# A change to a kernel

A Trainium2 kernel in raw Bass. Each change is traced through the code before it is run; then its result is given, and at the end why.

## The inputs

From the reference program:

~~~python
kernel_name = 'mk_macaron_d1_jaxref_r8_b0f5b7'
~~~

The reference program's inputs, by name, type and shape:

~~~text
L0_attn_x: float32 [16, 256, 128]
L0_attn_W_attn: float32 [128, 384]
L0_attn_b_attn: float32 [384]
L0_attn_W_proj: float32 [128, 128]
L0_attn_b_proj: float32 [128]
L0_ffn_Wg: float32 [16, 128]
L0_ffn_bg: float32 [16]
L0_ffn_Wgu: float32 [16, 128, 256]
L0_ffn_bgu: float32 [16, 256]
L0_ffn_Wd: float32 [16, 128, 128]
L0_ffn_bd: float32 [16, 128]
~~~

## The kernel

This version passes the check below. Parts that the changes do not touch are left out, as marked.

~~~python
from contextlib import ExitStack
import numpy as np
import concourse.bass as bass
from concourse import mybir
F32 = mybir.dt.float32
F32R = mybir.dt.float32r
BF16 = mybir.dt.bfloat16
I32 = mybir.dt.int32
U32 = mybir.dt.uint32
ALU = mybir.AluOpType
ACT = mybir.ActivationFunctionType
AX = mybir.AxisListType
P = 128
B, T, C = 16, 256, 128
N = B * T
NT = N // P
QUAD = 4
# ... lines 18 to 24 stand in the diff
TSIDE = NT // SIDES
REGION = N // SIDES + P
TILES = TSIDE * TOPK + E
TABW = 2 * TILES
LAST = C - 1
UNROLL = 8
DUOS = UNROLL // 2
TURNS = TILES // UNROLL
PAIRS = TILES // 2
ALPHA, LIMIT, EPS = 1.702, 7.0, 1e-5
ROUND = 1.5 * 2.0 ** 23
EW = 2 * F + C
WB = EW + C
NEG = -1e30
NEG_BELOW = 1e8
H, D = 16, 8
SCALE = D ** -0.5
GRP = 4
QT = T // P
HALF = P // 2
PARTS = HALF // D
QUARTER = P // 4
MAXP = 2
SLOTS = 4
# ... lines 49 to 56 stand in the diff
    "ranks": (25, 33, 41, 49, 53, 59),
# ... lines 58 to 64 stand in the diff
K_Z, K_MQ, K_MK = 338, 466, 594
K_SEL = K_MK + 2 * P
K_EW = K_SEL + 2 * P
K_W = K_EW + E
def shape_constants():
    p = np.arange(P)
    k = np.zeros((P, K_W), np.float32)
    k[:, K_ID:K_ID + P] = np.eye(P)
    k[:, K_TRI:K_TRI + P] = p[:, None] < p[None, :]
    k[:, K_E:K_E + E] = np.arange(E)
    k[:, K_EW:K_EW + E] = np.arange(E) * WB
    for g in range(SIDES):
        k[:, K_BASE + g * E:K_BASE + (g + 1) * E] = P + (g * E + np.arange(E)) * REGION
    k[:, K_ROW] = p
# ... lines 79 to 97 left out
    def wait(self, value=None):
# ... lines 99 to 106 left out
def build_block(nc, x, w_g, g_last, w_gu, up_last, w_d, b_d, attn_last, b_proj, w_attn, w_proj, konst, out):
    ctx = ExitStack()
    with ctx:
# ... lines 110 to 113 left out
        banks = ctx.enter_context(nc.psum_tensor("banks", [P, 8, 512], F32))
        bank = [banks[:, i, :] for i in range(8)]
# ... lines 116 to 135 left out
        vz = by_token[:, 0:SLOTS * QT * GRP * VW].rearrange("p (a w) -> p a w", w=VW)
# ... lines 137 to 143 left out
        lg = sb("lg", [P, NQ, QUAD, E])
# ... lines 145 to 149 left out
        macc = sb("macc", [P, NQ + SIDES, E], BF16)
        msum = sb("msum", [P, NQ, E])
        gap = sb("gap", [P, NT])
        rank = sb("rank", [P, NQ, QUAD, E])
        rsel = sb("rsel", [P, NQ, QUAD * TOPK, E])
# ... lines 155 to 180 left out
        masked = by_token[:, SLOTS * QT * GRP * VW:SLOTS * QT * GRP * VW + 3 * GRP * P]
# ... lines 182 to 200 left out
        pT = sb("pT", [P, 2, 3 * GRP * P])
# ... lines 202 to 212 left out
        def merged(f, q):
            return f == 1 and q < MERGED
        def rows_of(f, q):
            at = NT * C + q * QUAD * C if f == 0 else SLOTS * QT * GRP * VW + 3 * GRP * P + q * QUAD * C
# ... lines 217 to 239 left out
        def reads_until(n):
            return sum(at <= n for step in ("logits", "ranks") for at in ROUTED[step]) + 2 * (n >= TABLE_COUNTS) + (n >= TABLE_SUMS)
# ... lines 242 to 245 left out
        s_x = [sem(f"s_x{i}") for i in range(NQ)]
# ... lines 247 to 258 left out
        s_rank = sem("s_rank")
# ... lines 260 to 280 left out
        s_got = [sem(f"s_got{i}") for i in range(NQ)]
# ... lines 282 to 285 left out
        s_read = sem("s_read")
# ... lines 287 to 354 left out
        def _(sp):
            sp.dma_start(xr[:, 0:QUAD, :], x_t[:, 0:QUAD, :]).then_inc(s_x[0], 16)
            sp.dma_start(kc[:, 0:K_Z], konst[:, 0:K_Z]).then_inc(s_const, 16)
            for q in range(1, NQ):
# ... lines 359 to 382 left out
            def load(p, t, k, rows):
                beyond_first(sp, s_xTp, p * PAIRS + (t * DUOS + (k + 1 - DUOS)))
                for i in range(tiles_in(t, k)):
                    u = 2 * k + i
                    sp.dma_start(xt[:, u, :], rows_dram[bass.ds(rows[k % 2 * 2 + i], P), :]).then_inc(s_xt[u], 16)
            def load_turn(p, t):
                for k in range(DUOS):
                    if k % 2 == 0:
                        rows = registers(nc, sp, tab[0:1, p % SIDES, bass.ds(t * UNROLL + (TILES + 2 * k), 4)], SIDES * E * REGION)
                    load(p, t, k, rows)
# ... lines 393 to 420 left out
            for q in range(NQ):
                sp.wait_ge(s_comb, q + 1)
                sp.dma_start(out_t[:, QUAD * q:QUAD * q + QUAD, :], xr[:, QUAD * q:QUAD * q + QUAD, :]).then_inc(s_out, 16)
            sp.wait_ge(s_out, 16 * NQ)
        @block.gpsimd
        def _(pool):
# ... lines 427 to 478 left out
            def root(f, group, lo, hi):
                pool.wait_ge(s_veps, f * len(GROUPS) + group + 1)
                ts = slice(lo * QUAD, hi * QUAD)
                nc.gpsimd.tensor_tensor(rstd[:, ts], veps[:, ts], neghalf[:, ts], ALU.pow).then_inc(s_rstd, 1)
                if f == 1 and lo < MERGED:
                    pool.wait_ge(s_rstd, len(GROUPS) + group + 1)
                    nc.gpsimd.tensor_tensor(shift[:, ts], less[:, ts], rstd[:, ts], ALU.mult).then_inc(s_moved, 1)
            def scatter(f, those, paces=None):
                for j in those:
                    q, c = j // (QUAD * TOPK), j
                    if j % (QUAD * TOPK) == 0:
                        pool.wait_ge(s_pos, f * NQ + q + 1)
# ... lines 491 to 497 left out
            for f in range(2):
                if f == 0:
                    for group, (lo, hi) in enumerate(GROUPS[:-1]):
                        root(0, group, lo, hi)
                    scatter(0, range(0, 3))
                    root(0, len(GROUPS) - 1, *GROUPS[-1])
                    by_router = [pace for q in range(1, NQ) for pace in [(s_logit, q + 1)] * 2 + [(s_rank, q + 1)] * 3]
# ... lines 505 to 525 left out
                    def in_units(*units):
                        return [(a_max, min(low_parts_in(n), B * GRP)) for n in units]
                    for x in range(1, B // 2):
                        later, latest = x + 1 < B // 2, x + 2 < B // 2
# ... lines 530 to 551 left out
                        if later:
                            root_of_pair(x + 1)
                        if latest:
                            gather_pair(x + 2, every[3:4], of_units)
                            if x > 1:
                                root(1, x - 2, *GROUPS_2[x - 2])
                            gather_pair(x + 2, every[4:8], of_units)
                        elif later:
                            scatter(1, range(3, 4), in_units(u + 4))
                            root(1, x - 2, *GROUPS_2[x - 2])
                            scatter(1, range(4, 12), in_units(u + 4, u + 5, u + 5, u + 6, u + 6, u + 6, u + 7, u + 7))
                        else:
                            scatter(1, range(14, 19), in_units(u + 2, u + 2, u + 3, u + 3, u + 4))
                            root(1, x - 2, *GROUPS_2[x - 2])
# ... lines 566 to 572 stand in the diff
                    scatter(1, of_quads(6, 8))
                    for q in range(NQ):
                        if q % QSIDE == 0:
                            stored(SIDES + q // QSIDE)
                        paces = [(s_y, 3 * PAIRS + 4 + (q * QUAD * TOPK + j) * 2 // 3) for j in range(QUAD * TOPK)] if q < QSIDE else None
                        gather(q, last_results[:, q * QUAD * TOPK:(q + 1) * QUAD * TOPK, :], s_got[q], range(QUAD * TOPK), paces)
        def attention_scalar(act, normalise_rows, router):
            def evac_xT(x, at=7):
                act.wait_ge(a_Tp, x + 1)
                nc.scalar.activation(xaT[:, :], bank[at][:, :], ACT.Identity).then_inc(a_xT, 1)
            def high(which, x, at=7):
                act.wait_ge(a_made[which], x + 1)
                beyond_first(act, a_spread[which], x * 48)
                nc.scalar.activation(parts[which][:, 0, :], bank[at][:, :], ACT.Identity).then_inc(a_high[which], 1)
            def evac_v(x, half, at=7):
                act.wait_ge(a_v, x + 1)
                to = vz_pairs[:, half * 4 * QT * GRP:(half + 1) * 4 * QT * GRP, 0:3:2, 0:D]
# ... lines 590 to 600 left out
            def evac_sums(b):
                act.wait_ge(a_pv, (b + 1) * GRP)
# ... lines 603 to 607 left out
            def first_pair(p, t, k):
# ... lines 609 to 621 left out
            def unit(t, s):
# ... lines 623 to 636 left out
                if steps.normalise is not None:
                    normalise(steps.normalise)
# ... lines 639 to 642 left out
                router(t, s)
            def normalise(x):
                act.wait_ge(a_moved, x - 1)
                act.wait_ge(a_Tp, x)
                for i in range(QUAD):
                    last = nc.scalar.activation(xa[:, i, 0:LAST], xr[:, x * QUAD + i, 0:LAST], ACT.Identity, bias=a_shift[:, i:i + 1], scale=a_rs[:, i:i + 1])
                last.then_inc(a_xn, 1)
            def units():
                evac_max(0, 0)
                attention_units(unit)
                evac_sums(B - 1)
                evac_y_channels(B - 1)
            return first_pair, units
        @block.scalar
        def _(act):
            act.dma_start(wg[:, :], w_g).then_inc(s_const, 16)
            act.dma_start(wg_last[:, :], g_last.partition_broadcast(P)).then_inc(s_const, 16)
            def evac_xn(f, q):
                act.wait_ge(s_xnTp, f * NQ + q + 1)
                if merged(f, q):
                    act.wait_ge(s_logit, f * NQ + q)
                elif q >= 2:
                    act.wait_ge(s_logit, f * NQ + q - 1)
                nc.scalar.activation(xnT_of(f, q), turn_bank(f, q), ACT.Identity).then_inc(s_xnT, 1)
            def normalise_rows(t, s):
                q = routed(t * UNITS + s, "rows")
# ... lines 669 to 673 left out
            def router(t, s):
                q = routed(t * UNITS + s, "rows")
                if q is not None:
                    evac_xn(1, q)
            for f in range(2):
                if f == 0:
                    first_pair, units = attention_scalar(act, normalise_rows, router)
                else:
                    units()
                def weigh_tokens():
                    act.wait_ge(s_mask, (f + 1) * NQ)
                    nc.scalar.activation(wts[:, 0, :], gap[:, :], ACT.Sigmoid).then_inc(s_wts, 1)
                    nc.scalar.activation(wts[:, 1, :], gap[:, :], ACT.Sigmoid, scale=-1.0).then_inc(s_wts, 1)
# ... lines 687 to 696 stand in the diff
                    weigh_tokens()
                if f == 0:
                    act.wait_ge(s_wexp, 64)
                    act.wait_ge(s_fixed, 4)
                held = {}
                def copy_weights(p, t, k):
                    if isinstance(t, int) and (t, k) == (0, 0):
                        act.wait_ge(s_tab, 32 * (p + 1))
                    key = (p, t if isinstance(t, int) else str(t), k // 2)
                    if key not in held:
                        held[key] = registers(nc, act, tab[0:1, p % SIDES, bass.ds(t * UNROLL + k // 2 * 4, 4)], (E - 1) * WB)
                    beyond_first(act, s_y, p * PAIRS + (t * DUOS + (k + 1 - DUOS)))
                    for i in range(tiles_in(t, k)):
                        last = nc.scalar.activation(w_tile[:, 2 * k + i, :], w_all[:, bass.ds(held[key][k % 2 * 2 + i], EW)], ACT.Identity)
                    last.then_inc(s_w, 1)
                def evac_x(p, t, k):
                    act.wait_ge(s_xTp, p * PAIRS + (t * DUOS + (k + 1)))
                    rows = tiles_in(t, k) * P
                    nc.scalar.activation(xT[:, k % 2, 0:rows], bank[k % 2][:, 0:rows], ACT.Identity).then_inc(s_xT, 1)
                def sigmoid(p, t, k):
                    act.wait_ge(s_gu, p * PAIRS + (t * DUOS + (k + 1)))
                    rows = tiles_in(t, k) * P
                    nc.scalar.activation(sig[:, k % 2, :, :].rearrange("p n f -> p (n f)")[:, 0:rows], bank[2 + k % 2][:, 0:rows],
                                         ACT.Sigmoid, scale=ALPHA).then_inc(s_sig, 1)
                def store(p, t, k):
                    act.wait_ge(s_ysb[k], p * TURNS + (t + 1))
                    n = tiles_in(t, k)
                    act.dma_start(results_t[p % SIDES][:, bass.ds(t * UNROLL + 2 * k, n), :], ysb[:, k, 0:n, :]).then_inc(s_store[k], 16)
# ... lines 725 to 731 stand in the diff
                ch.wait()
                ch.mark(nc.vector.memset(spare[:, :], 0.0))
            def stats(x):
                dve.wait_ge(a_comb, x + 1)
                ch.mark(nc.vector.memset(spare[:, :], 0.0))
                for i in range(QUAD):
                    ch.mark(nc.vector.bn_stats(a_st6[:, i, :], row(x, i)))
                settle()
                for i in range(QUAD):
                    ch.mark(nc.vector.bn_aggr(a_mv[:, i, :], a_st6[:, i, :]))
                ch.wait()
                nc.vector.tensor_scalar(a_less[:, :], a_mv[:, :, 0], -1.0, None, ALU.mult)
                nc.vector.tensor_scalar(a_ve[:, :], a_mv[:, :, 1], EPS, None, ALU.add).then_inc(a_veps, 1)
            def normalise(x):
                dve.wait_ge(a_rstd, x + 1)
                beyond_first(dve, a_Tp, x)
                if isinstance(x, int) and x == 0:
                    nc.vector.memset(xa[:, :, LAST:C], 1.0)
                for i in range(QUAD):
                    last = nc.vector.tensor_scalar(xa[:, i, 0:LAST], row(x, i)[:, 0:LAST], a_mv[:, i, 0:1], a_rs[:, i:i + 1], ALU.subtract, ALU.mult)
                last.then_inc(a_xn, 1)
# ... lines 753 to 761 left out
            def late_max(t, s):
# ... lines 763 to 765 left out
                for g in range(GRP):
                    row_max(n, g, 1)
            def early_max(t, s):
                n = t * UNITS + s
                dve.wait_ge(a_s, n + 1)
                for g in range(GRP):
                    row_max(n, g, 0)
                dve.wait_ge(a_read, (n + 1) * QT * GRP)
# ... lines 774 to 782 left out
            def add_attention(b):
                dve.wait_ge(a_proj, b + 2)
                rows = xs[:, bass.ds((b + 1) * QT, QT), :].rearrange("p n c -> p (n c)")
                nc.vector.tensor_tensor(rows, bank[7][:, 0:QT * C], rows, ALU.add).then_inc(a_x2, 1)
# ... lines 787 to 793 left out
            def first_pair(p, t, k):
                if p == 0 and t == 0:
                    if k == 0:
                        in_tiles(0)
                    if k == 2:
                        in_tiles(1)
                if p != 1:
                    return
                if (t, k) == (TURNS - 2, 1):
                    stats(0)
                if (t, k) == (TURNS - 2, 2):
                    normalise(0)
# ... lines 806 to 809 left out
                if (t, k) == (TURNS, 0):
                    stats(1)
                if (t, k) == (TURNS, 1):
                    normalise(1)
            def unit(t, s):
# ... lines 815 to 818 left out
                router(t, s, True)
                if steps.q is not None:
                    split_rest(0, steps.q)
                if steps.k is not None:
                    split_rest(1, steps.k)
                if steps.divide is not None:
                    divide(steps.divide)
                if steps.scores_next:
                    early_max(*after(t, s, 2))
                if steps.add is not None:
                    add_attention(steps.add)
                if steps.combine is not None:
                    stats(steps.combine)
                router(t, s, False)
            def units():
                for s in range(2):
# ... lines 835 to 841 stand in the diff
        def _(dve):
            ch = Chain(dve, s_vec)
            def setup():
                dve.wait_ge(s_const, 48)
                nc.vector.tensor_copy(tri[:, :], kc[:, K_TRI:K_TRI + P]).then_inc(s_setup, 1)
                ch.mark(nc.vector.memset(ones[:, :], 1.0))
                nc.vector.tensor_tensor(wg[0:LAST, :], wg[0:LAST, :], wg_last[0:LAST, :], ALU.subtract).then_inc(s_setup, 1)
                ch.mark(nc.vector.tensor_copy(utri[:, :], kc[0:E, K_U:K_U + 2 * E]))
                ch.mark(nc.vector.memset(macc[:, :, :], 0.0))
            for f in range(2):
                def stats(q):
                    if f == 0:
                        dve.wait_ge(s_x[q], 16)
                    else:
                        dve.wait_ge(a_x2, 2 * q + 3)
                    for t in range(QUAD * q, QUAD * q + QUAD):
                        ch.mark(nc.vector.bn_stats(st6[:, t, :], xr[:, t, :]))
                    ch.wait()
                    for t in range(QUAD * q, QUAD * q + QUAD):
                        ch.mark(nc.vector.bn_aggr(mv[:, t, :], st6[:, t, :]))
                def variances(q0, q1):
                    ch.wait()
                    ts = slice(QUAD * q0, QUAD * q1)
                    if f == 1:
                        nc.vector.tensor_scalar(less[:, ts], mv[:, ts, 0], -1.0, None, ALU.mult)
                    nc.vector.tensor_scalar(veps[:, ts], mv[:, ts, 1], EPS, None, ALU.add).then_inc(s_veps, 1)
                def normalise(q):
                    if f == 1 and q == NQ - 1:
                        nc.vector.memset(last_row[:, :, LAST:C], 1.0)
                    dve.wait_ge(s_rstd, len(GROUPS) + group_of(q) + 1 if f == 1 else root_of(q) + 1)
                    for t in range(QUAD * q, QUAD * q + QUAD):
                        last = nc.vector.tensor_scalar(rows_of(f, q)[:, t - QUAD * q, 0:LAST], xr[:, t, 0:LAST], mv[:, t, 0:1], rstd[:, t:t + 1],
                                                       ALU.subtract, ALU.mult)
                    last.then_inc(s_xn, 1)
                reads = {}
                def read(q, what, ins):
                    if merged(f, q):
                        ins.then_inc(s_read, 1)
# ... lines 880 to 882 left out
                def after_read(q, what):
                    if merged(f, q):
                        dve.wait_ge(s_read, reads[what, q])
                    else:
                        ch.wait()
                def read_logits(q):
                    dve.wait_ge(s_logit, f * NQ + q + 1)
                    read(q, "logits", nc.vector.tensor_copy(lg[:, q, :, :], logits_bank(f, q).rearrange("p (n e) -> p n e", n=QUAD)))
                def best(q):
                    ts = slice(QUAD * q, QUAD * q + QUAD)
                    after_read(q, "logits")
# ... lines 894 to 914 left out
                def top2(q):
                    best(q)
                    choose(q)
                def read_ranks(q):
                    dve.wait_ge(s_rank, f * NQ + q + 1)
                    read(q, "ranks", nc.vector.tensor_tensor(rank[:, q, :, :], ranks_bank(f, q).rearrange("p (n e) -> p n e", n=QUAD),
                                                             kc[:, K_BASE + q // QSIDE * E:K_BASE + (q // QSIDE + 1) * E].unsqueeze(1).to_broadcast([P, QUAD, E]), ALU.add))
                def positions(q):
                    after_read(q, "ranks")
                    for k in range(TOPK):
                        ch.mark(nc.vector.tensor_tensor(
                            rsel[:, q, :, :].rearrange("p (n k) e -> p n k e", k=TOPK)[:, :, k, :],
                            oh[:, QUAD * q:QUAD * q + QUAD, k, :], rank[:, q, :, :], ALU.mult))
                    ch.wait()
                    cs = slice(QUAD * TOPK * q, QUAD * TOPK * (q + 1))
                    ch.mark(nc.vector.tensor_reduce(posf[:, cs], rsel[:, q, :, :], AX.X, ALU.add))
                    ch.wait()
                    nc.vector.tensor_copy(posi[:, cs], posf[:, cs]).then_inc(s_pos, 1)
# ... lines 933 to 943 left out
                def router(t, s, reading):
                    n = t * UNITS + s
                    if reading:
                        if reads_until(n) > reads_until(n - 1):
                            dve.wait_ge(a_mT, n + 2)
                        if routed(n, "logits") is not None:
                            read_logits(routed(n, "logits"))
                        if routed(n, "ranks") is not None:
                            read_ranks(routed(n, "ranks"))
                        if n == TABLE_COUNTS:
                            table_counts(2)
                        if n == TABLE_SUMS:
                            table_rest(2)
                        return
                    if routed(n, "stats") is not None:
                        stats(routed(n, "stats"))
                        variances(*GROUPS_2[routed(n, "stats")])
                    if routed(n, "best") is not None:
                        best(routed(n, "best"))
                    if routed(n, "mask") is not None:
# ... lines 964 to 974 stand in the diff
                        reads[what, p] = len(reads) + 1
                    else:
                        ch.mark(ins)
                def after_counted(p, what):
                    if p == SIDES:
                        dve.wait_ge(s_read, reads[what, p])
                    else:
                        ch.wait()
                def table_counts(p):
                    base = K_BASE + p % SIDES * E
                    dve.wait_ge(s_count, p + 1)
                    counted(p, "tokens", nc.vector.tensor_tensor(delta[:, p % SIDES, :], counts_bank(p)[:, P:P + E], kc[:, base:base + E], ALU.add))
                    counted(p, "counts", nc.vector.tensor_scalar(cnt[:, :], counts_bank(p)[0:E, 0:P], 1.0 / P, (P - 1.0) / P - 0.5 + 0.5 / P, ALU.mult, ALU.add))
                    after_counted(p, "counts")
                    ch.mark(nc.vector.tensor_scalar(cntr[:, :], cnt[:, :], ROUND, None, ALU.add))
                    ch.wait()
                    nc.vector.tensor_scalar(ntile[:, :], cntr[:, :], -ROUND, None, ALU.add).then_inc(s_ntile, 1)
                def table_rest(p):
                    dve.wait_ge(s_cum, p + 1)
                    counted(p, "sums", nc.vector.tensor_copy(cum[:, :], cum_bank(p)))
                    after_counted(p, "sums")
                    ch.mark(nc.vector.scalar_tensor_tensor(out=delta[:, p % SIDES, :], in0=cum[:, 0:E], scalar=float(P),
                                                           in1=delta[:, p % SIDES, :], op0=ALU.mult, op1=ALU.subtract))
                    ch.mark(nc.vector.tensor_scalar(below[:, :], cum[:, :], kc[:, K_ROW:K_ROW + 1], None, ALU.is_le))
                    ch.wait()
                    ch.mark(nc.vector.tensor_tensor(hot[:, :], below[:, E:2 * E], below[:, 0:E], ALU.subtract))
                    ch.mark(nc.vector.tensor_scalar(rowof[:, :], delta[:, p % SIDES, :], -1.0, kc[:, K_ROW128:K_ROW128 + 1], ALU.mult, ALU.add))
                    ch.wait()
                    ch.mark(nc.vector.tensor_tensor(tmp2[:, 0, :], hot[:, :], kc[:, K_EW:K_EW + E], ALU.mult))
                    ch.mark(nc.vector.tensor_tensor(tmp2[:, 1, :], hot[:, :], rowof[:, :], ALU.mult))
                    ch.wait()
                    ch.mark(nc.vector.tensor_reduce(tabf[:, :], tmp2[:, :, :], AX.X, ALU.add))
                    ch.wait()
                    beyond_first(dve, s_tab, 32 * p)
                    nc.vector.tensor_copy(tabc[:, :], tabf[:, :]).then_inc(s_table, 1)
                def table(p):
                    table_counts(p)
                    table_rest(p)
                def in_tiles(p):
                    g = p % SIDES
                    cs = slice(g * TSIDE * TOPK, (g + 1) * TSIDE * TOPK)
                    moved = rsel[:, g * QSIDE:(g + 1) * QSIDE, :, :].rearrange("p q a e -> p (q a) e")
                    ch.mark(nc.vector.tensor_tensor(moved, oh[:, g * TSIDE:(g + 1) * TSIDE, :, :].rearrange("p n k e -> p (n k) e"),
                                                    delta[:, g, :].unsqueeze(1).to_broadcast([P, TSIDE * TOPK, E]), ALU.mult))
                    ch.wait()
                    ch.mark(nc.vector.tensor_reduce(ofs[:, :], moved, AX.X, ALU.add))
                    ch.wait()
                    nc.vector.tensor_tensor(tilepos[:, cs], ofs[:, :], posf[:, cs], ALU.add).then_inc(s_tilepos, 1)
                def adjust(n):
                    w_of = w_all.rearrange("p (e w) -> p e w", e=E)[0:LAST, 4 * n:4 * n + 4, 0:2 * F]
                    dve.wait_ge(s_wexp, 64)
                    nc.vector.tensor_tensor(w_of, w_of, gu_last[0:LAST, n * 8 * F:(n + 1) * 8 * F].rearrange("p (e w) -> p e w", e=4),
                                            ALU.subtract).then_inc(s_fixed, 1)
                def adjust_attention():
# ... lines 1029 to 1035 stand in the diff
                        variances(*GROUPS[group])
                    spread_of(0)
                    setup()
                    normalise(0)
                    spread_of(1)
                    spread_of(2)
                    for q in range(NQ):
                        if 0 < q < NQ - 1:
                            normalise(q + 1)
                        read_logits(q)
                        top2(q)
                        if q == 0:
                            normalise(1)
                        if q == 1:
# ... lines 1050 to 1054 left out
                        read_ranks(q)
                        positions(q)
# ... lines 1057 to 1061 left out
                else:
                    units()
                    stats(NQ - 1)
                    variances(NQ - 1, NQ)
# ... lines 1066 to 1071 left out
                def gate(p, t, k):
                    dve.wait_ge(s_sig, p * PAIRS + (t * DUOS + (k + 1)))
                    gu = bank[2 + k % 2]
                    rows = tiles_in(t, k) * P
                    gated, ups = (buf[:, k % 2, :, :].rearrange("p n f -> p (n f)")[:, 0:rows] for buf in (sig, upc))
                    ch.mark(nc.vector.scalar_tensor_tensor(out=gated, in0=gu[:, 0:rows], scalar=LIMIT, in1=gated, op0=ALU.min, op1=ALU.mult))
                    ch.mark(nc.vector.tensor_scalar(ups, gu[:, 2 * P:2 * P + rows], LIMIT, -LIMIT, ALU.min, ALU.max))
                    ch.wait()
                    nc.vector.scalar_tensor_tensor(out=gT[:, k, 0:rows], in0=ups, scalar=1.0, in1=gated, op0=ALU.add, op1=ALU.mult).then_inc(s_gated, 1)
                held = {}
                def evac_y(p, t, k):
                    if isinstance(t, int) and (t, k) == (0, 0):
                        dve.wait_ge(s_tab, 32 * (p + 1))
                    key = (p, t if isinstance(t, int) else str(t), k // 2)
                    if key not in held:
                        held[key] = registers(nc, dve, tab[0:1, p % SIDES, bass.ds(t * UNROLL + k // 2 * 4, 4)], (E - 1) * WB)
                    beyond_first(dve, s_store[k], p * TURNS * 16 + t * 16)
                    dve.wait_ge(s_y, p * PAIRS + (t * DUOS + (k + 1)))
                    for i in range(tiles_in(t, k)):
                        last = nc.vector.tensor_tensor(ysb[:, k, i, :], bank[6 + k % 2][:, i * C:(i + 1) * C],
                                                       w_all[:, bass.ds(held[key][k % 2 * 2 + i] + EW, C)], ALU.add)
                    last.then_inc(s_ysb[k], 1)
                def last_groups(p, t, k):
                    if p != SIDES:
# ... lines 1096 to 1121 stand in the diff
                    continue
                halve_weights()
                for q in range(NQ):
                    dve.wait_ge(s_got[q], 16 * QUAD * TOPK)
                    for k in range(TOPK):
                        for t in range(q * QUAD, (q + 1) * QUAD):
                            ins = nc.vector.scalar_tensor_tensor(out=xr[:, t, :], in0=last_results[:, t * TOPK + k, :],
                                                                 scalar=wts[:, k, t:t + 1], in1=xr[:, t, :], op0=ALU.mult, op1=ALU.add)
                            if k < TOPK - 1:
                                ch.mark(ins)
# ... lines 1132 to 1138 stand in the diff
                    last = nc.tensor.transpose(bank[at][:, i * P:(i + 1) * P], xa[:, i, :], ident)
                last.then_inc(a_Tp, 1)
            def project(which, x, at=7):
                if which == 0:
                    pe.wait_ge(a_xT, x + 1)
                nc.tensor.matmul(bank[at][:, :], w_in[:, which * C:(which + 1) * C], xaT[:, :], start=True, stop=True).then_inc(a_made[which], 1)
            def values(x, at=7):
                for i in range(QUAD):
                    for h in range(2):
                        last = nc.tensor.matmul(bank[at][h * HALF:(h + 1) * HALF, i * C:(i + 1) * C], xaT[:, i * P + h * HALF:i * P + (h + 1) * HALF],
                                                w_in[:, 2 * C:3 * C], start=i == 0, stop=i == QUAD - 1)
                last.then_inc(a_v, 1)
            def slot_of(s, g):
                return s % GRP ^ g % 2
            def head(s, g):
                v, j = s // GRP, slot_of(s, g)
                r = j % 2 * HALF
                return slice(r, r + HALF), v // 2, 2 * g + j // 2, v % 2 * T
            def late_scores(t, s):
                n, v, j = t * UNITS + s, s // GRP, s % GRP
                if j == 0 and v % 2 == 0:
                    pe.wait_ge(a_stack[v // 2], (t + 1) * 32)
                beyond_first(pe, a_read, n * QT * GRP - GRP)
# ... lines 1162 to 1168 left out
            def early_score(t, s, g):
                q, k = stack
                r, pair, m, o = head(s, g)
                return nc.tensor.matmul(bank[0][:, g * P:(g + 1) * P], q[r, pair, m, o:o + P], k[r, pair, m, o:o + P],
                                        start=g == 0, stop=g == GRP - 1)
# ... lines 1174 to 1187 left out
            def weights(t, s, ahead):
# ... lines 1189 to 1236 left out
                if ahead:
                    pe.wait_ge(a_mT, n + 2)
                    if reads_until(n) > reads_until(n - 1):
                        pe.wait_ge(s_read, reads_until(n))
# ... lines 1241 to 1254 left out
            def weigh_values(t, s):
                n, v, j = t * UNITS + s, s // GRP, s % GRP
# ... lines 1257 to 1261 left out
                for kt in range(QT):
                    for g in range(GRP):
                        slot = slot_of(s, g)
                        at = slot // 2 * 6 * D + slot % 2 * 2 * D
                        of_head = vz[:, (v * QT + kt) * GRP + g, at:at + QUARTER]
                        c = slot // 2 * T
                        c0 = (g % 2 * 2 + g // 2) * T
                        w = pT[:, s % 2, c0:c0 + T] if kt == 0 else pT[:, s % 2, GRP * T + g * P:GRP * T + (g + 1) * P]
                        last = nc.tensor.matmul(bank[6][g * QUARTER:(g + 1) * QUARTER, c + kt * P:c + T], of_head, w,
                                                start=j == 0 and kt == 0, stop=j == GRP - 1 and kt == 1)
# ... lines 1272 to 1292 left out
            def first_pair(p, t, k):
# ... lines 1294 to 1320 left out
            def bank7_free(t, s):
                q = routed(t * UNITS + s, "rows")
                if q is not None:
                    pe.wait_ge(s_xnT, NQ + q + 1)
                else:
                    bank7_read(t, s)
            def unit(t, s):
# ... lines 1328 to 1349 left out
                if reads_until(n) > reads_until(n - 1):
                    pe.wait_ge(a_mT, n + 2)
                    small_products(n)
                weights(t, s, after(t, s, 2) if steps.scores_next else None)
                if s0 > 0:
                    weigh_values(*after(t0, s0 - 1, 0))
                if steps.project is not None:
                    project_out(steps.project)
                if routed(n, "rows") is not None:
                    bank7_read(t, s)
                    turn_rows(routed(n, "rows"))
            def units():
                late_scores(0, 0)
                early_scores(0, 0)
                late_scores(0, 1)
                max_T(0, 0)
                early_scores(0, 1)
                for k in range(DUOS):
# ... lines 1368 to 1376 stand in the diff
        @block.tensor
        def _(pe):
            pe.wait_ge(s_const, 48)
            pe.wait_ge(s_setup, 2)
            for f in range(2):
                def transposes(q):
                    pe.wait_ge(s_xn, f * NQ + q + 1)
                    if q >= 2:
                        pe.wait_ge(s_xnT, f * NQ + q - 1)
                    to = turn_bank(f, q)
                    for i in range(QUAD):
                        last = nc.tensor.transpose(to[:, i * P:(i + 1) * P], rows_of(f, q)[:, i, :], ident)
                    last.then_inc(s_xnTp, 1)
                def logits(q):
                    pe.wait_ge(s_xnT, f * NQ + q + 1)
                    if q >= 2:
                        pe.wait_ge(s_mask, f * NQ + q - 1)
                    for i in range(QUAD):
                        last = nc.tensor.matmul(logits_bank(f, q)[:, i * E:(i + 1) * E], xnT_of(f, q)[:, i * P:(i + 1) * P], wg[:, :],
                                                start=True, stop=True)
                    last.then_inc(s_logit, 1)
                def ranks(q):
                    pe.wait_ge(s_mask, f * NQ + q + 1)
                    if q >= 2:
                        pe.wait_ge(s_pos, f * NQ + q - 1)
                    o = ranks_bank(f, q)
                    nc.tensor.matmul(o, tri[:, :], mask[:, QUAD * q:QUAD * q + QUAD, :].rearrange("p n e -> p (n e)"), start=True, stop=False)
                    for i in range(QUAD - 1):
                        n = QUAD - 1 - i
                        nc.tensor.matmul(o[:, (i + 1) * E:].rearrange("p (n e) -> p n e", n=n), ones[:, :],
                                         mask[:, QUAD * q + i, :].unsqueeze(1).to_broadcast([P, n, E]), start=False, stop=False)
                    nc.tensor.matmul(o.rearrange("p (n e) -> p n e", n=QUAD), ones[:, :],
                                     macc[:, before(q), :].unsqueeze(1).to_broadcast([P, QUAD, E]), start=False, stop=True).then_inc(s_rank, 1)
                def small_products(n):
                    if routed(n, "logits") is not None:
                        logits(routed(n, "logits"))
                    if routed(n, "ranks") is not None:
                        ranks(routed(n, "ranks"))
                    if n == TABLE_COUNTS:
                        counts(2)
                    if n == TABLE_SUMS:
                        sums(2)
                def counts(p):
                    nc.tensor.matmul(counts_bank(p)[0:E, 0:P], macc[:, before(QSIDE * (p % SIDES + 1) - 1) + 1, :], ones[:, :], start=True, stop=True)
                    nc.tensor.matmul(counts_bank(p)[:, P:P + E], ones[:, :], macc[:, before(QSIDE * (p % SIDES + 1) - 1) + 1, :], start=True, stop=True).then_inc(s_count, 1)
                def sums(p):
# ... lines 1423 to 1429 stand in the diff
                    counts(p)
                    sums(p)
                    pe.wait_ge(s_table, p + 1)
                if f == 0:
                    for q in range(NQ + 1):
                        if q < NQ:
                            transposes(q)
                            logits(q)
                        if q != 1:
                            ranks(max(q - 1, 0))
                        if q == QSIDE:
                            table(0)
                    table(1)
                def last_groups(p, t, k):
# ... lines 1444 to 1462 stand in the diff
                        loads = TURNS - (2 * k + i == UNROLL - 1)
                        pe.wait_ge(s_xt[2 * k + i], p * loads * 16 + (t * 16 + 16))
                    for i in range(tiles_in(t, k)):
                        last = nc.tensor.transpose(bank[k % 2][:, i * P:(i + 1) * P], xt[:, 2 * k + i, :], ident)
                    last.then_inc(s_xTp, 1)
                def gate_up(p, t, k):
                    pe.wait_ge(s_w, p * PAIRS + (t * DUOS + (k + 1)))
                    pe.wait_ge(s_xT, p * PAIRS + (t * DUOS + (k + 1)))
                    beyond_first(pe, s_gated, p * PAIRS + (t * DUOS + (k - 1)))
                    for i in range(tiles_in(t, k)):
                        for which in range(2):
                            for h in range(2):
                                at = which * 2 * P + i * P
# ... lines 1476 to 1489 left out
                expert_passes(pe, f, (1, turn_x), (2, gate_up), (4, down), hook=first_pair if f == 0 else last_groups)
class Steps:
    def __init__(self, t, s):
        v, j = s // GRP, s % GRP
# ... lines 1494 to 1497 left out
        def pair(ahead):
            x = t * 2 + half + ahead
            return x if not isinstance(x, int) or x < B // 2 else None
# ... lines 1501 to 1503 left out
        self.divide = self.add = self.combine = self.normalise = None
# ... lines 1505 to 1511 left out
        else:
            if j == 0:
                self.v, self.normalise = pair(1), pair(2)
# ... lines 1515 to 1530 left out
def group_of(q):
    return next(group for group, (lo, hi) in enumerate(GROUPS_2) if lo <= q < hi)
# ... lines 1533 to 1575 left out
_OUT = (B, T, C)
def kernel(**inputs):
# ... lines 1578 to 1584 left out
    parts = {
# ... lines 1586 to 1595 left out
        "w_proj": w["L0_attn_W_proj"].reshape(GRP, 2, 2, D, C).transpose(1, 0, 2, 3, 4).reshape(C, C),
# ... lines 1597 to 1607 left out
~~~

## The check

Each version is built for the chip and then run in the instruction-level simulator with its race detector on. The run must end, and the outputs must be finite and agree with the reference within bounds. A version can fail by a data race, a semaphore race, a deadlock, NaN or inf, wrong values, a read of memory that it has not written, or a refusal by the build. The simulator fills memory that was never written with NaN and refuses most reads of bytes that still belong to an earlier tile. The race detector takes semaphore waits and drains, with what follows from them, as order. Queue order serves between TensorE's matmuls and transposes, except in the row-tile case below; on another engine it does not order a compute instruction's write after an earlier compute instruction's read, whatever the distance. It also counts as data races, when nothing orders them, two engines on one PSUM bank and 32-partition quadrant, reads included; two matmuls from different row tiles of one tiling mode into one bank and quadrant; and two Pool instructions in which different Q7 cores both read or both write the same 16 partitions, the cores being counted from each operand's start partition. A wait on an engine's compute instruction covers its earlier compute instructions. Most reads of SBUF or PSUM bytes last written under another tensor's name are refused, padding included.

## Change 1, to the kernel above

~~~diff
--- before.py
+++ after.py
@@ -18,7 +18,7 @@
 NQ = NT // QUAD
 GROUPS = ((0, 1), (1, 2), (2, 4), (4, 8))
 GROUPS_2 = tuple((q, q + 1) for q in range(NQ))
-MERGED = NQ - 2
+MERGED = NQ - 1
 E, TOPK, F = 16, 2, 128
 SIDES = 2
 QSIDE = NQ // SIDES
@@ -49,8 +49,8 @@
 UNITS = SLOTS * GRP
 TURNS_A = B // SLOTS
 ROUTED = {
-    "stats": (12, 20, 28, 36, 44, 52),
-    "rows": (14, 22, 30, 38, 46, 54),
+    "stats": (12, 20, 28, 36, 44, 52, 60),
+    "rows": (14, 22, 30, 38, 46, 54, 62),
     "logits": (15, 23, 31, 39, 47, 55),
     "best": (21, 29, 37, 45, 50, 56),
     "mask": (23, 31, 39, 47, 51, 57),
@@ -58,7 +58,6 @@
     "positions": (26, 34, 42, 50, 54, 60),
 }
 TABLE_COUNTS, TABLE_SUMS = 51, 56
-LAST_STATS, LAST_ROWS = 60, 62
 K_ID, K_TRI = 0, 128
 K_E, K_BASE, K_ROW, K_ROW128 = 256, 272, 304, 305
 K_U = 306
@@ -566,7 +565,7 @@
                             scatter(1, range(19, 26), in_units(u + 5, u + 5, u + 6, u + 6, u + 6, u + 7, u + 7))
                             u += UNITS // 2
                             scatter(1, range(26, 37), in_units(u, u, u, u + 1, u + 1, u + 2, u + 2, u + 2, u + 3, u + 3, u + 4))
-                            root(1, MERGED, *GROUPS_2[MERGED])
+                            root(1, MERGED - 1, *GROUPS_2[MERGED - 1])
                             scatter(1, range(37, 48), in_units(u + 5, u + 5) + [(a_pv, u + n) for n in (5, 5, 6, 6, 6, 7, 7, 7, 8)])
                 else:
                     root(1, NQ - 1, *GROUPS_2[NQ - 1])
@@ -687,10 +686,8 @@
                 def last_groups(p, t, k):
                     if p == SIDES:
                         at = t * DUOS + k
-                        if at == 0:
+                        if at == 2:
                             evac_xn(1, MERGED)
-                        if at == 4:
-                            evac_xn(1, MERGED + 1)
                 if f == 0:
                     for q in range(NQ):
                         evac_xn(0, q)
@@ -725,7 +722,7 @@
                 expert_passes(act, f, (1, evac_x), (2, sigmoid), (0, copy_weights), (5, store), hook=first_pair if f == 0 else last_groups)
                 if f == 1:
                     weigh_tokens()
-        def attention_vector(dve, ch, router, in_tiles):
+        def attention_vector(dve, ch, router, last_choice, last_positions, in_tiles):
             def row(x, i):
                 return xr[:, bass.ds(x * QUAD + i, 1), :].rearrange("p a c -> p (a c)")
             def settle():
@@ -835,7 +832,9 @@
                     late_max(0, s)
                     early_max(0, s)
                 attention_units(unit)
+                last_choice(MERGED - 1)
                 divide(B - 1)
+                last_positions(MERGED - 1)
                 add_attention(B - 1)
             return first_pair, units
         @block.vector
@@ -964,11 +963,12 @@
                         choose(routed(n, "mask"))
                     if routed(n, "positions") is not None:
                         positions(routed(n, "positions"))
-                    if n == LAST_STATS:
-                        stats(MERGED)
-                        variances(*GROUPS_2[MERGED])
-                    if n == LAST_ROWS:
-                        normalise(MERGED)
+                def last_choice(q):
+                    read_logits(q)
+                    top2(q)
+                def last_positions(q):
+                    read_ranks(q)
+                    positions(q)
                 def counted(p, what, ins):
                     if p == SIDES:
                         ins.then_inc(s_read, 1)
@@ -1029,7 +1029,7 @@
                     dve.wait_ge(s_watt, 48)
                     nc.vector.tensor_tensor(w_in[0:LAST, :], w_in[0:LAST, :], w_in_last[0:LAST, :], ALU.subtract).then_inc(s_asetup, 1)
                 if f == 0:
-                    first_pair, units = attention_vector(dve, ch, router, in_tiles)
+                    first_pair, units = attention_vector(dve, ch, router, last_choice, last_positions, in_tiles)
                     def spread_of(group):
                         for q in range(*GROUPS[group]):
                             stats(q)
@@ -1096,26 +1096,20 @@
                         return
                     at = t * DUOS + k
                     if at == 1:
+                        normalise(MERGED)
+                    if at == 4:
                         read_logits(MERGED)
                         top2(MERGED)
-                    if at == 2:
-                        normalise(MERGED + 1)
-                    if at == 4:
+                    if at == 6:
                         read_ranks(MERGED)
                         positions(MERGED)
-                    if at == 6:
-                        read_logits(MERGED + 1)
-                        top2(MERGED + 1)
-                    if at == 8:
-                        read_ranks(MERGED + 1)
-                        positions(MERGED + 1)
+                    if at == 7:
+                        table_counts(3)
                     if at == 9:
-                        table_counts(3)
+                        table_rest(3)
                     if at == 11:
-                        table_rest(3)
+                        in_tiles(2)
                     if at == 13:
-                        in_tiles(2)
-                    if at == 15:
                         in_tiles(3)
                 expert_passes(dve, f, (2, gate), (4, evac_y), chain=(ch, 2), hook=first_pair if f == 0 else last_groups)
                 if f == 0:
@@ -1132,7 +1126,7 @@
                         if k < TOPK - 1:
                             ch.wait()
                     ins.then_inc(s_comb, 1)
-        def attention_tensor(pe, small_products, turn_rows):
+        def attention_tensor(pe, small_products, turn_rows, last_logits, last_ranks):
             def rows_T(x, at=7):
                 pe.wait_ge(a_xn, x + 1)
                 for i in range(QUAD):
@@ -1368,9 +1362,11 @@
                     pe.wait_ge(s_ysb[k], 2 * TURNS)
                 pe.wait_ge(a_xT, 2)
                 attention_units(unit)
+                last_logits(MERGED - 1)
                 weigh_values(TURNS_A - 1, UNITS - 1)
                 bank7_free(TURNS_A - 1, UNITS - 1)
                 tokens_first(B - 1)
+                last_ranks(MERGED - 1)
                 channels_first(B - 1)
                 project_out(B - 1)
             return first_pair, units
@@ -1423,7 +1419,7 @@
                     pe.wait_ge(s_ntile, p + 1)
                     nc.tensor.matmul(cum_bank(p), ntile[:, :], utri[:, :], start=True, stop=True).then_inc(s_cum, 1)
                 if f == 0:
-                    first_pair, units = attention_tensor(pe, small_products, transposes)
+                    first_pair, units = attention_tensor(pe, small_products, transposes, logits, ranks)
                 else:
                     units()
                 def table(p):
@@ -1444,19 +1440,14 @@
                     if p != SIDES:
                         return
                     at = t * DUOS + k
-                    if at == 0:
+                    if at == 2:
                         transposes(MERGED)
+                    if at == 3:
                         logits(MERGED)
-                    if at == 3:
+                    if at == 5:
                         ranks(MERGED)
-                    if at == 4:
-                        transposes(MERGED + 1)
-                    if at == 5:
-                        logits(MERGED + 1)
-                    if at == 7:
-                        ranks(MERGED + 1)
                         counts(3)
-                    if at == 10:
+                    if at == 8:
                         sums(3)
                 def turn_x(p, t, k):
                     for i in range(tiles_in(t, k)):
~~~

### Trace

1. Hunks in order:
 - MERGED goes 6 to 7 (NT=32, NQ=8). ROUTED "stats" gains 60 and "rows" gains 62; LAST_STATS and LAST_ROWS go.
 - Pool: root(1, MERGED-1), still group 6.
 - ACT: last_groups runs evac_xn(1,7) at step 2 only.
 - DVE: attention_vector takes last_choice and last_positions. After the units the order is last_choice(6), divide(15), last_positions(6), add_attention(15). The LAST_STATS/LAST_ROWS branches go. last_groups handles q=7 alone, with table 3 and in_tiles moved earlier.
 - PE: after the units the order is logits(6), weigh_values, bank7_free, tokens_first, ranks(6), channels_first, project_out. last_groups handles q=7 alone.

2. Statistics of q=6. At n=60 `stats(routed(n, "stats"))` gives q=6, with `a_x2` >= 15 as before, and variances(6,7) raises `s_veps` to 4+7=11. Pool's root(1,6) waits for 4+6+1=11, raises `s_rstd` to 11, and since 6 < 7 also forms `shift` and raises `s_moved` after `pool.wait_ge(s_rstd, 11)`. `less` is written for every f==1 group. Inputs exist.

3. Does anybody still normalise q=6? The DVE call at 62 is gone, but ACT's `normalise_rows` takes q from routed "rows", so 62 gives q=6; its body is left out. `s_xn` must reach 15 for transposes(6). ACT made increments 9 to 14 in the same way, so 15 follows. DVE makes 16 in normalise(7), after its wait on `s_logit` >= 15, which needs `s_xnT` 15. The increments from two engines are ordered.

4. Could ACT at 62 wait on Pool for ever? Pool's preceding scatters pace to u+4, the same distance as for root(1,5) against units 52 and 54. j<=36 needs q=4 positions, done at 54. No cycle.

5. Column LAST for q=6: `normalise` sets ones only for q == NQ-1, in last_row. q=6 never got its ones there under DVE either, so the writer is a left-out line that does not depend on which engine normalises. q=7 still goes through that memset.

6. Bank 7 at n=62: `bank7_read(t, s)` then turn_rows(6). ACT's evac_xn(1,6) waits `s_logit` >= 14 (logits(5), n=55). PE's logits(6) waits `s_xnT` >= 15 before tokens_first writes bank 7, so the evacuation is ordered ahead of it.

7. s_read counts: six logits, six ranks, two counts, one sum = 15 by n=59. read_logits(6) makes 16 and read_ranks(6) makes 17. `reads[...] = len(reads)+1` is consistent with DVE order. The number is met.

8. Deadlock at the tail. DVE last_choice needs logits(6), first in PE's tail. It raises `s_mask` to 15. divide(15) comes next, with weigh_values and tokens_first issued on PE without needing last_positions. ranks(6) waits `s_mask` >= 15 and `s_pos` >= 13, both met. last_positions waits `s_rank` >= 15. add_attention waits the projection. No circle. Pool's quads 6 and 7 wait `s_pos` 15 and 16, both produced.

9. Who guards the PSUM of the small products? In a unit, PE waits `a_mT` >= n+2, issues small_products(n), and in weights, `if ahead`, waits `s_read` >= reads_until(n) before the next early scores. The bank helper is left out. The printed lines narrow it: early_score writes `bank[0]`, the pair of waits a_mT and s_read stands where early scores for unit n+2 are issued, and units() orders early_scores(0,0), max_T(0,0), early_scores(0,1). The max transposes and the small products thus share bank 0 with the early scores; banks 6 and 7 are taken by values and rows. This is an inference from the protocol.

10. logits(6) at the tail: the last small products before it (n=59, with ahead 61) were fenced by `s_read` >= 15. Bank 0's evacuation of max 63 must precede PE's use of it in weights(63), whose lines are left out. ranks(6) follows `s_mask` 15, which follows DVE's read of logits(6). Both writes look ordered.

11. And after ranks(6)? DVE's read_ranks(6) reads ranks_bank(1,6) and raises `s_read` to 17. Does PE wait for 17, or for `s_pos` 15, before it writes that bank again? PE's next instructions are channels_first(15) and project_out(15). Their inputs come from divide(15) and ACT's evacuations; divide stands before last_positions on DVE, so waiting for it does not cover the read. Then comes the expert pass.

12. turn_x(2,0,0): its printed waits are only `pe.wait_ge(s_xt[2 * k + i], ...)`, then `nc.tensor.transpose(bank[k % 2][...])`, bank 0 for k=0. Does the load imply DVE's read? SP's load waits `s_xTp` >= 2*PAIRS-3 and needs table 2, whose sums were at n=56. Nothing there comes after unit 63. The prologue of expert_passes is left out.

13. The next PE wait that covers read_ranks(6) is transposes(7) at step 2, on `s_xn` >= 16 from normalise(7), or gate_up's waits on later data. Both come after the first turn_x write. Formerly no merged read came after n=59, and q=6 was routed through the unmerged banks, so this gap is new. The PSUM page of the Trainium skill says a TensorE write and a VectorE read of one bank and quadrant must be kept apart, whatever the address.

14. Remaining places: q=7 in the expert pass. transposes(7) after DVE step 1; logits(7) waits `s_xnT` 16 and `s_mask` 14; ranks(7) waits `s_mask` 16; counts(3), `s_ntile` 4, sums(3) keep their semaphores. DVE steps 4, 6, 7, 9, 11, 13 follow PE steps 3, 5, 5, 8 in step. evac_xn(1,7) waits `s_xnTp` 16, which covers logits(6) in PE order. No new hazard.

15. Weighing: counts and semaphores agree, and no values are lost. The fault most likely met is DVE's read of ranks(6) in bank 0 against the first transposes of pass 2, ordered by no wait that is printed. In time the read would usually come first, so values would survive while the detector objects. The doubt lies in the left-out bank helper and the pass prologue. Forecast: a data race on a PSUM bank.

Verdict before the run: it fails with a data race (chance of passing: 40 in 100).

### Result

The version failed with a data race.

~~~text
PsumBankConflict: PSUM bank conflict (core 0): PE WRITE(banks) and the earlier DVE READ(banks) both use PSUM bank 0, partitions 0-31, and nothing orders them: the earlier instruction is DVE instruction #2028 and engine PE is only synchronized with DVE instructions through #2027.
Prior Instruction I-7979 : DVE TensorTensor wait:S[s_rank]>=15 out=[dt.float32@rank_set+384:[[512, 128], [1, 64]]] in=[dt.float32@banks_set+320:[[4096, 128], [1, 64]], dt.float32@konst_sb_set+288:[[1122, 128], [0, 4], [1, 16]]] op=AluOpType.add  update:S[s_read]++1
Current Instruction I-14026 :  PE Matmult wait:S[s_xt1]>=208 out=[dt.float32@banks_set:[[4096, 128], [1, 128]]] in=[dt.float32@konst_sb_set:[[1122, 128], [1, 128]], dt.float32@xt_set:[[1024, 128], [1, 128]]] start_tensor_calc=True stop_tensor_calc=True is_transpose=True tile_size=(128, 128) tile_position=(0, 0) 
~~~

## Trying a fix

Steps 11 to 13 of the trace found this. I-7979 is the DVE add in `read_ranks(6)`, after `s_rank` >= 15, and raises `s_read` to 17 as step 7 counts. I-14026 is the PE transpose of `turn_x` into bank 0, waiting only for `s_xt1` >= 208.

~~~diff
--- before.py
+++ after.py
@@ -1370,4 +1370,5 @@
                 channels_first(B - 1)
                 project_out(B - 1)
+                pe.wait_ge(s_read, reads_until(TURNS_A * UNITS) + 2)
             return first_pair, units
         @block.tensor
~~~

`reads_until(64)` is 15, and the two tail reads make 17, so PE cannot begin the expert pass before the reported read completes. DVE reaches that read after `divide(B - 1)` and needs only `ranks(6)`, which PE has issued, so no circle closes. A larger count would deadlock, but none is due. The remaining risk is the rescheduled `last_groups` for q=7, whose bank helpers are left out and whose later steps may hide a second conflict. Chance of passing: 85 in 100.

The patched version passed the check.

The run confirms that waiting for `s_read` >= 17 orders the read before pass 2; the patched version was not run on a chip. `s_xt1` >= 208 is the wait that the message prints on I-14026; the loop `for i in range(tiles_in(t, k))` of `turn_x` also waits on `s_xt[0]` before it. The patch cures the fault and keeps the whole change. The first printed PE work of pass 2 is the transpose into bank 0, which this wait puts after that read. The wait could also stand in `turn_x` before its first transpose, but not under `p < SIDES`, since in the first passes `s_read` is still 0 and the wait would never end; that form was not run.

## Why change 1 failed

The deciding rule, from the check and the Trainium skill's PSUM page, is that a TensorE write and a VectorE read must be kept apart on one bank and quadrant, at any address. Before the change the in-loop `pe.wait_ge(s_read, reads_until(n))` covered every merged read. A chip is exposed too: an overlap in time raises `PSUM_COLLISION` and can give wrong ranks. The bytes themselves are disjoint: `turn_x` writes columns 0 to 255 of bank 0, and `read_ranks(6)` reads columns 320 to 383, so a write that has finished before the read leaves the ranks as they were.

The trace in hindsight. The forecast was right, and steps 11 to 13 decided it. Recounting gives `s_read` 15 by unit 59, then 16 and 17, `s_rank` 15, and 15 for `a_x2`, as stated.

Step 9 inferred bank 0 for the merged products from the protocol, the helper being left out; the `banks_set+320` of the message settles it for the ranks of q=6, which are what failed. Step 12 left the prologue of the expert pass open; the message shows that nothing in it orders this read before the write. Step 10 rested on the left-out lines of `weights`; the patched version keeps that order unchanged and passes. The pacing of step 4 was likewise not what failed.

To carry over. When reads of a shared PSUM bank are placed after the end of a loop whose in-loop wait protects the reads inside it, find the next writer of that bank in the following phase and check that it is ordered after the last such read, not merely after its own input data.
